# Gate-weighted candidate mixing and its reduction moved wholly onto the Vector engine in a recurrent kernel

A Trainium2 kernel in raw Bass, reviewed for correctness before it was run.

## The reference

~~~python
import numpy as np
import jax
import jax.numpy as jnp
def _softmax(x, axis=-1):
    return jax.nn.softmax(x, axis=axis)
def _gelu(x):
    return jax.nn.gelu(x, approximate=True)
def _silu(x):
    return jax.nn.silu(x)
def _sigmoid(x):
    return jax.nn.sigmoid(x)
def _layernorm(x, axis=-1, eps=1e-05):
    m = jnp.mean(x, axis=axis, keepdims=True)
    v = jnp.var(x, axis=axis, keepdims=True)
    return (x - m) / jnp.sqrt(v + eps)
def _scatter_add(tgt, idx, src, axis=0):
    return tgt.at[idx].add(src)
def _segment_sum(src, seg, n):
    return jax.ops.segment_sum(src, seg, n)
kernel_name = 'mk_rec_standalone_d1_rec_r8_b27c3e'
def setup_inputs(seed: int=0):
    np.random.seed(seed)
    _w = jnp.asarray
    def _rec_inputs():
        import jax
        import jax.numpy as jnp
        _rk = jax.random.key(seed)
        r_x = -0.000392918 + 0.999932 * jax.random.normal(jax.random.fold_in(_rk, 1), (2048, 256, 32), jnp.float32)
        r_y = jax.random.uniform(jax.random.fold_in(_rk, 2), (2048, 256), jnp.float32, 0.0, 0.999998)
        r_error0 = jax.random.uniform(jax.random.fold_in(_rk, 3), (2048,), jnp.float32, 0.0, 0.999706)
        r_gate0 = jax.random.uniform(jax.random.fold_in(_rk, 4), (2048, 8), jnp.float32, 0.0, 0.241025)
        return (r_x, r_y, r_error0, r_gate0)
    r_x, r_y, r_error0, r_gate0 = _rec_inputs()
    def _L0_rec_setup():
        import jax, jax.numpy as jnp
        import numpy as np
        MEM, C, S, T_TRAJ, D_IN, H, ENC = (20, 8, 32, 24, 32, 16, 64)
        B, T = (256, 256)
        def _lstm_cell(xt, h, c, wih, whh, b):
            g = xt @ wih + h @ whh + b
            i, f, gg, o = jnp.split(g, 4, axis=1)
            c = jax.nn.sigmoid(f) * c + jax.nn.sigmoid(i) * jnp.tanh(gg)
            h = jax.nn.sigmoid(o) * jnp.tanh(c)
            return (h, c)
        def _clamp01(t):
            return jax.nn.relu(t) - jax.nn.relu(t - 1.0)
        def _forward(x, y, error0, gate0, We, Ue, be, Wx, Ws, bk, enc_w1, enc_b1, enc_w2, enc_b2, gate_w, gate_b, lstm_wih1, lstm_whh1, lstm_b1, lstm_wih2, lstm_whh2, lstm_b2):
            b = x.shape[0]
            mem0 = jnp.zeros((b, MEM, T_TRAJ + 1), x.dtype).at[:, :, -1].set(0.5)
            zS = jnp.zeros((b, S), x.dtype)
            zH = jnp.zeros((b, H), x.dtype)
            carry0 = (zS, error0, gate0, mem0, zH, zH, zH, zH)
            def step(carry, xy):
                xt, yt = xy
                st, err, gs, mem, h1, c1, h2, c2 = carry
                encoded = jnp.tanh(xt @ We + st @ Ue + be)
                new_state = jnp.tanh(jnp.einsum('bd,cds->bcs', xt, Wx) + jnp.einsum('bs,cst->bct', st, Ws) + bk)
                inp = jnp.concatenate([encoded, err[:, None]], axis=1)
                mem = jnp.concatenate([inp[:, None, :], mem[:, :-1, :]], axis=1)
                a = jax.nn.relu(mem.reshape(b, -1) @ enc_w1 + enc_b1)
                agent_in = jax.nn.relu(a @ enc_w2 + enc_b2)
                h1, c1 = _lstm_cell(agent_in, h1, c1, lstm_wih1, lstm_whh1, lstm_b1)
                h2, c2 = _lstm_cell(h1, h2, c2, lstm_wih2, lstm_whh2, lstm_b2)
                gate = jax.nn.softmax(h2 @ gate_w + gate_b, axis=1)
                theta = _clamp01(jnp.mean(jnp.abs(mem[:, :10, -1]), axis=1) * 2.5)[:, None]
                gate = gate * theta + gs * (1.0 - theta)
                st = jnp.einsum('bc,bcs->bs', gate, new_state)
                pred = _clamp01(st[:, -1])
                err = pred - yt
                return ((st, err, gate, mem, h1, c1, h2, c2), pred)
            _, preds = jax.lax.scan(step, carry0, (jnp.swapaxes(x, 0, 1), jnp.swapaxes(y, 0, 1)))
            return jnp.swapaxes(preds, 0, 1)
        key = jax.random.key(seed)
        ks = jax.random.split(key, 16)
        rn = lambda k, shape, s: jax.random.normal(k, shape, jnp.float32) * s
        return {'x': jax.random.normal(ks[0], (B, T, D_IN), jnp.float32), 'y': jax.random.uniform(ks[1], (B, T), dtype=jnp.float32), 'error0': jax.random.uniform(ks[2], (B,), dtype=jnp.float32), 'gate0': jax.nn.softmax(jax.random.uniform(ks[3], (B, C), dtype=jnp.float32), axis=1), 'We': rn(ks[4], (D_IN, T_TRAJ), 0.15), 'Ue': rn(ks[5], (S, T_TRAJ), 0.15), 'be': jnp.zeros((T_TRAJ,), jnp.float32), 'Wx': rn(ks[6], (C, D_IN, S), 0.15), 'Ws': rn(ks[7], (C, S, S), 0.15), 'bk': jnp.zeros((C, S), jnp.float32), 'enc_w1': rn(ks[8], (MEM * (T_TRAJ + 1), ENC), 0.05), 'enc_b1': jnp.zeros((ENC,), jnp.float32), 'enc_w2': rn(ks[9], (ENC, H), 0.1), 'enc_b2': jnp.zeros((H,), jnp.float32), 'gate_w': rn(ks[10], (H, C), 0.2), 'gate_b': jnp.zeros((C,), jnp.float32), 'lstm_wih1': rn(ks[11], (H, 4 * H), 0.2), 'lstm_whh1': rn(ks[12], (H, 4 * H), 0.2), 'lstm_b1': jnp.zeros((4 * H,), jnp.float32), 'lstm_wih2': rn(ks[13], (H, 4 * H), 0.2), 'lstm_whh2': rn(ks[14], (H, 4 * H), 0.2), 'lstm_b2': jnp.zeros((4 * H,), jnp.float32)}
    _L0_rec_all = _L0_rec_setup()
    _L0_rec_in = {k: v for k, v in _L0_rec_all.items() if k in ('We', 'Ue', 'be', 'Wx', 'Ws', 'bk', 'enc_w1', 'enc_b1', 'enc_w2', 'enc_b2', 'gate_w', 'gate_b', 'lstm_wih1', 'lstm_whh1', 'lstm_b1', 'lstm_wih2', 'lstm_whh2', 'lstm_b2')}
    del _L0_rec_all
    return {'r_x': r_x, 'r_y': r_y, 'r_error0': r_error0, 'r_gate0': r_gate0, 'L0_rec_We': _L0_rec_in['We'], 'L0_rec_Ue': _L0_rec_in['Ue'], 'L0_rec_be': _L0_rec_in['be'], 'L0_rec_Wx': _L0_rec_in['Wx'], 'L0_rec_Ws': _L0_rec_in['Ws'], 'L0_rec_bk': _L0_rec_in['bk'], 'L0_rec_enc_w1': _L0_rec_in['enc_w1'], 'L0_rec_enc_b1': _L0_rec_in['enc_b1'], 'L0_rec_enc_w2': _L0_rec_in['enc_w2'], 'L0_rec_enc_b2': _L0_rec_in['enc_b2'], 'L0_rec_gate_w': _L0_rec_in['gate_w'], 'L0_rec_gate_b': _L0_rec_in['gate_b'], 'L0_rec_lstm_wih1': _L0_rec_in['lstm_wih1'], 'L0_rec_lstm_whh1': _L0_rec_in['lstm_whh1'], 'L0_rec_lstm_b1': _L0_rec_in['lstm_b1'], 'L0_rec_lstm_wih2': _L0_rec_in['lstm_wih2'], 'L0_rec_lstm_whh2': _L0_rec_in['lstm_whh2'], 'L0_rec_lstm_b2': _L0_rec_in['lstm_b2']}
def reference(r_x, r_y, r_error0, r_gate0, L0_rec_We, L0_rec_Ue, L0_rec_be, L0_rec_Wx, L0_rec_Ws, L0_rec_bk, L0_rec_enc_w1, L0_rec_enc_b1, L0_rec_enc_w2, L0_rec_enc_b2, L0_rec_gate_w, L0_rec_gate_b, L0_rec_lstm_wih1, L0_rec_lstm_whh1, L0_rec_lstm_b1, L0_rec_lstm_wih2, L0_rec_lstm_whh2, L0_rec_lstm_b2):
    import jax
    import jax.numpy as jnp
    def _L0_rec_ref(x, y, error0, gate0, We, Ue, be, Wx, Ws, bk, enc_w1, enc_b1, enc_w2, enc_b2, gate_w, gate_b, lstm_wih1, lstm_whh1, lstm_b1, lstm_wih2, lstm_whh2, lstm_b2):
        import jax, jax.numpy as jnp
        import numpy as np
        MEM, C, S, T_TRAJ, D_IN, H, ENC = (20, 8, 32, 24, 32, 16, 64)
        B, T = (256, 256)
        def _lstm_cell(xt, h, c, wih, whh, b):
            g = xt @ wih + h @ whh + b
            i, f, gg, o = jnp.split(g, 4, axis=1)
            c = jax.nn.sigmoid(f) * c + jax.nn.sigmoid(i) * jnp.tanh(gg)
            h = jax.nn.sigmoid(o) * jnp.tanh(c)
            return (h, c)
        def _clamp01(t):
            return jax.nn.relu(t) - jax.nn.relu(t - 1.0)
        def _forward(x, y, error0, gate0, We, Ue, be, Wx, Ws, bk, enc_w1, enc_b1, enc_w2, enc_b2, gate_w, gate_b, lstm_wih1, lstm_whh1, lstm_b1, lstm_wih2, lstm_whh2, lstm_b2):
            b = x.shape[0]
            mem0 = jnp.zeros((b, MEM, T_TRAJ + 1), x.dtype).at[:, :, -1].set(0.5)
            zS = jnp.zeros((b, S), x.dtype)
            zH = jnp.zeros((b, H), x.dtype)
            carry0 = (zS, error0, gate0, mem0, zH, zH, zH, zH)
            def step(carry, xy):
                xt, yt = xy
                st, err, gs, mem, h1, c1, h2, c2 = carry
                encoded = jnp.tanh(xt @ We + st @ Ue + be)
                new_state = jnp.tanh(jnp.einsum('bd,cds->bcs', xt, Wx) + jnp.einsum('bs,cst->bct', st, Ws) + bk)
                inp = jnp.concatenate([encoded, err[:, None]], axis=1)
                mem = jnp.concatenate([inp[:, None, :], mem[:, :-1, :]], axis=1)
                a = jax.nn.relu(mem.reshape(b, -1) @ enc_w1 + enc_b1)
                agent_in = jax.nn.relu(a @ enc_w2 + enc_b2)
                h1, c1 = _lstm_cell(agent_in, h1, c1, lstm_wih1, lstm_whh1, lstm_b1)
                h2, c2 = _lstm_cell(h1, h2, c2, lstm_wih2, lstm_whh2, lstm_b2)
                gate = jax.nn.softmax(h2 @ gate_w + gate_b, axis=1)
                theta = _clamp01(jnp.mean(jnp.abs(mem[:, :10, -1]), axis=1) * 2.5)[:, None]
                gate = gate * theta + gs * (1.0 - theta)
                st = jnp.einsum('bc,bcs->bs', gate, new_state)
                pred = _clamp01(st[:, -1])
                err = pred - yt
                return ((st, err, gate, mem, h1, c1, h2, c2), pred)
            _, preds = jax.lax.scan(step, carry0, (jnp.swapaxes(x, 0, 1), jnp.swapaxes(y, 0, 1)))
            return jnp.swapaxes(preds, 0, 1)
        return _forward(x, y, error0, gate0, We, Ue, be, Wx, Ws, bk, enc_w1, enc_b1, enc_w2, enc_b2, gate_w, gate_b, lstm_wih1, lstm_whh1, lstm_b1, lstm_wih2, lstm_whh2, lstm_b2)
    y = _L0_rec_ref(r_x, r_y, r_error0, r_gate0, L0_rec_We, L0_rec_Ue, L0_rec_be, L0_rec_Wx, L0_rec_Ws, L0_rec_bk, L0_rec_enc_w1, L0_rec_enc_b1, L0_rec_enc_w2, L0_rec_enc_b2, L0_rec_gate_w, L0_rec_gate_b, L0_rec_lstm_wih1, L0_rec_lstm_whh1, L0_rec_lstm_b1, L0_rec_lstm_wih2, L0_rec_lstm_whh2, L0_rec_lstm_b2)
    return y
_drawn_inputs = setup_inputs
def setup_inputs(seed=0):
    import zlib
    import numpy as np
    out = dict(_drawn_inputs(seed))
    spreads = {'L0_rec_be': (0.0, 2.0),
     'L0_rec_bk': (0.0, 0.1),
     'L0_rec_enc_b1': (0.0, 2.0),
     'L0_rec_enc_b2': (0.0, 2.0),
     'L0_rec_gate_b': (0.0, 0.1),
     'L0_rec_lstm_b1': (0.0, 2.0),
     'L0_rec_lstm_b2': (0.0, 0.1)}
    factors = {'r_y': 8.0,
     'r_error0': 57.372,
     'L0_rec_We': 7.459,
     'L0_rec_Ue': 8.0,
     'L0_rec_enc_w1': 7.445,
     'L0_rec_enc_w2': 4.673,
     'L0_rec_lstm_whh1': 13.785}
    for name, (base, spread) in spreads.items():
        noise = np.random.default_rng([zlib.crc32(name.encode()), seed]).standard_normal(out[name].shape)
        drawn = base * np.exp(spread * noise) if base else spread * noise
        out[name] = jnp.asarray(drawn.astype(out[name].dtype))
    for name, factor in factors.items():
        out[name] = (out[name] * factor).astype(out[name].dtype)
    return out
~~~

## The kernel before

This version passed the check below.

Parts that the change does not touch are left out, as marked.

~~~python
from contextlib import ExitStack
import numpy as np
import concourse.bass as bass
import concourse.mybir as mybir
from concourse.alu_op_type import AluOpType as ALU
FP32, FP16 = mybir.dt.float32, mybir.dt.float16
ACT = mybir.ActivationFunctionType
AX = mybir.AxisListType.X
BATCH, STEPS, D_IN = 2048, 256, 32
MEM, C, S, TRAJ, H, ENC = 20, 8, 32, 24, 16, 64
P = 128
GROUPS = 4
TILES = BATCH // P // GROUPS
GB = TILES * P
INP = TRAJ + 1
NS = C * S
PER_TILE = 5
HT = MEM // PER_TILE
HROWS = PER_TILE * INP
WINDOW = 10
LOOPS = (STEPS - 1) // PER_TILE
FIRST_SLOT = PER_TILE - 1
DEPTH = 5
XROWS = 3 * D_IN + 2
AHEAD_A, AHEAD_B = 3, 2
TABLE = 2 * MEM + 2
PARTS = 3
OUT_AT = 256
CELL_IN = TILES * H
MIX_V = 2
assert 1 + LOOPS * PER_TILE == STEPS and HT * PER_TILE == MEM
def recurrent_kernel(nc, x_t, y, error0, gate0, w, ident_c, columns_c, out):
    ctx = ExitStack()
    with ctx:
        def sb(name, shape, dt=FP32):
            return ctx.enter_context(nc.sbuf_tensor(name, shape, dt))
        def sem(name):
            return ctx.enter_context(nc.semaphore(name))
        ident = sb("ident", [P, P])
        ident16 = sb("ident16", [P, P], FP16)
        columns = sb("columns", [P, 2])
        row_scale0, err_rows = (columns[:, c:c + 1] for c in range(2))
        w_x = sb("w_x", [P, NS + TRAJ], FP16)
        w_s = sb("w_s", [P, NS + TRAJ], FP16)
        bias_low = sb("bias_low", [P, NS + TRAJ], FP16)
        enc1_table = sb("enc1_table", [P, TABLE, 2, ENC], FP16)
        now_stage = sb("now_stage", [P, 2, ENC])
        now_parts = sb("now_parts", [P, 2, ENC], FP16)
        w_now = sb("w_now", [P, ENC], FP16)
        w_enc2 = sb("w_enc2", [P, 2 * H])
        enc1_bias = sb("enc1_bias", [P, 1])
        enc2_bias = sb("enc2_bias", [CELL_IN, 1])
        cell_w = [sb(f"cell_w{n}", [P, TILES, 4 * H]) for n in range(2)]
        gate_w = sb("gate_w", [CELL_IN, TILES, C])
        CELL_COLS = TILES * 4 * H
        ROW_COLS = 2 * CELL_COLS + TILES * C
        bias_row = sb("bias_row", [1, ROW_COLS])
        bias_parts = sb("bias_parts", [2, ROW_COLS], FP16)
        bias_low_row = sb("bias_low_row", [1, ROW_COLS], FP16)
        ones16 = sb("ones16", [2, P], FP16)
        ones = sb("ones", [P, TILES])
        ys = sb("ys", [P, BATCH // P, STEPS])
        preds = ys
        err_ring = sb("err_ring", [P, BATCH // P, WINDOW])
        x_a = sb("x_a", [AHEAD_A * D_IN, BATCH])
        xh_a = sb("xh_a", [AHEAD_A * D_IN, BATCH], FP16)
        xl_a = sb("xl_a", [AHEAD_A * D_IN, BATCH], FP16)
        x_b = sb("x_b", [AHEAD_B * D_IN, BATCH])
        xh_b = sb("xh_b", [AHEAD_B * D_IN, BATCH], FP16)
        xl_b = sb("xl_b", [AHEAD_B * D_IN, BATCH], FP16)
        xs = sb("xs", [P, PER_TILE, BATCH], FP16)
        hist = sb("hist", [P, 2, HT, BATCH], FP16)
        w_hist = sb("w_hist", [P, PER_TILE, HT, 2, ENC], FP16)
        state_t = sb("state_t", [P, GROUPS, GB], FP16)
        enc = sb("enc", [P, GROUPS, TILES, INP])
# ... lines 76 to 81 left out
        gates = [sb(f"gates{n}", [P, GROUPS, TILES, 5, H]) for n in range(2)]
        added = [sb(f"added{n}", [P, GROUPS, TILES, 2, H]) for n in range(2)]
        tanh_c = [sb(f"tanh_c{n}", [P, GROUPS, TILES, H]) for n in range(2)]
        cand = sb("cand", [P, GROUPS, TILES, S, C])
        mixed = sb("mixed", [P, 2, TILES, S, C])
        staged = cand[:, :, :, :, :].rearrange("p g j s c -> p (g j s c)")
        x_stage = staged[:, 0:NS + TRAJ]
        s_stage = staged[:, NS + TRAJ:2 * (NS + TRAJ)]
        enc1_stage = staged[:, 2 * (NS + TRAJ):2 * (NS + TRAJ) + MEM * ENC].rearrange("p (m e) -> p m e", e=ENC)
        pred_now = sb("pred_now", [P, GROUPS, TILES])
        state = sb("state", [P, GROUPS, TILES, S])
        state_parts = sb("state_parts", [P, GROUPS, TILES, PARTS, S], FP16)
        peak = sb("peak", [P, GROUPS, TILES])
        logit = sb("logit", [P, GROUPS, TILES, C])
        expd = sb("expd", [P, GROUPS, TILES, C])
        total = sb("total", [P, GROUPS, TILES])
        share = sb("share", [P, GROUPS, TILES])
        weighted = sb("weighted", [P, GROUPS, TILES, C])
        fresh = sb("fresh", [P, GROUPS, TILES, C])
        gate = sb("gate", [P, GROUPS, TILES, C])
        err_sum = sb("err_sum", [P, GROUPS, TILES])
        theta = sb("theta", [P, GROUPS, TILES])
        one_theta = sb("one_theta", [P, GROUPS, TILES])
        kept = sb("kept", [P, GROUPS, TILES, C])
        cand_ps = ctx.enter_context(nc.psum_tensor("cand_ps", [P, TILES * NS], FP32))
        a_ps = [ctx.enter_context(nc.psum_tensor(f"a_ps{n}", [P, 512], FP32)) for n in range(2)]
        chain = [ctx.enter_context(nc.psum_tensor(f"chain{g}", [P, 512], FP32)) for g in range(GROUPS)]
        s_load, s_zero, s_fix, s_prep = sem("s_load"), sem("s_zero"), sem("s_fix"), sem("s_prep")
        s_out = sem("s_out")
        s_xa, s_xb = sem("s_xa_loaded"), sem("s_xb_loaded")
        s_xha, s_xla = sem("s_xa_high"), sem("s_xa_low")
        s_xhb, s_xlb = sem("s_xb_high"), sem("s_xb_low")
        s_xs = [sem(f"s_xs_slot{u}") for u in range(PER_TILE)]
        s_wh = [sem(f"s_w_hist_slot{u}") for u in range(PER_TILE)]
        s_hist = [sem(f"s_hist_group{g}") for g in range(GROUPS)]
        (q_encps, q_enc, q_encl, q_inpps, q_inp, q_aps, q_a, q_candps, q_cand) = (
            sem(f"q_{n}") for n in ("encps", "enc", "encl", "inpps", "inp", "aps", "a",
                                    "candps", "cand"))
        (q_errsum, q_theta, q_onetheta, q_kept, q_pred, q_err, q_errh, q_ring, q_predout) = (
            sem(f"q_{n}") for n in ("errsum", "theta", "onetheta", "kept", "pred", "err", "errh",
                                    "ring", "predout"))
        q_cps, q_gates, q_added, q_cell, q_tanhc, q_h, q_hps, q_ht = (
            [sem(f"q_{n}{c}") for c in range(2)]
            for n in ("cps", "gates", "added", "cell", "tanhc", "h", "hps", "ht"))
        (q_cinps, q_cin, q_hnext, q_logps, q_peak, q_logit, q_exp, q_total, q_share, q_fresh,
         q_gate, q_mixv, q_mixp, q_sumv, q_sump, q_sh, q_sl, q_stps, q_st) = (
            sem(f"q_{n}") for n in ("cinps", "cin", "hnext", "logps", "peak", "logit", "exp",
                                    "total", "share", "fresh", "gate", "mixv", "mixp", "sumv",
                                    "sump", "sh", "sl", "stps", "st"))
        block = ctx.enter_context(nc.Block())
        def over_s(t, g, j):
            n = j.stop - j.start
            return t[:, g, j, :].rearrange("p j (o c) -> p j o c", o=1).to_broadcast([P, n, S, C])
        def slot_of(u):
            return u % PER_TILE
        def entry_of(u):
            return (1 + u) % PER_TILE
        def run_phases(eng, phase, turn_start=None):
            items = [None] * DEPTH
            for p in range(GROUPS):
                items = [(p, p + 1, -1)] + items[:DEPTH - 1]
                phase(items, None)
            with eng.Fori(0, LOOPS) as turn:
                base = eng.snap(turn * (GROUPS * PER_TILE))
                extra = turn_start(turn) if turn_start else None
                items = [(g, eng.snap(base + (g + 1)), -1) for g in reversed(range(GROUPS))]
                for u in range(PER_TILE):
                    for g in range(GROUPS):
                        n = eng.snap(base + (GROUPS * (u + 1) + g + 1))
                        items = [(g, n, u)] + items[:DEPTH - 1]
                        phase(items, extra)
            items = [(g, GROUPS * (STEPS - 1) + g + 1, -1) for g in reversed(range(GROUPS))]
            for p in range(DEPTH - 1):
                items = [None] + items[:DEPTH - 1]
                phase(items, "end")
        def load_by(eng):
            def load(dst, src):
                eng.dma_start(dst, src).then_inc(s_load, 16)
                loads[0] += 16
            return load
        loads = [0]
        @block.sync
        def _(sp):
            load = load_by(sp)
            load(ident[:, :], ident_c)
            load(columns[:, :], columns_c)
            load(gate[:, :, :, :], gate0.rearrange("(g j p) c -> p g j c", g=GROUPS, p=P))
            load(x_b[0:D_IN, :], x_t[0:D_IN, :])
            load(x_a[:, :], x_t[D_IN:D_IN * (1 + AHEAD_A), :])
            load(ys[:, :, :], y.rearrange("(n p) t -> p n t", p=P))
            sp.wait_ge(s_zero, ZEROED)
            for q in range(PARTS):
                rows = slice(32 * q, 32 * q + 32)
                load(x_stage[rows, 0:NS].rearrange("d (c s) -> d c s", c=C),
                     w["Wx"].rearrange("c d s -> d c s"))
# ... lines 177 to 184 left out
            for s in range(PER_TILE):
                rows = slice(INP * s, INP * s + INP)
                load(enc1_stage[rows, s + 1:MEM, :], ages[:, 1:MEM - s, :])
                if s:
# ... lines 189 to 191 left out
            for half in range(2):
                rows = slice(ENC * half, ENC * half + ENC)
                load(w_enc2[rows, H * half:H * half + H], w["enc_w2"])
                load(enc1_bias[rows, :], w["enc_b1"].rearrange("(e o) -> e o", o=1))
# ... lines 196 to 203 left out
            def spread(high, low, row, slot):
                rows = slice(D_IN * row, D_IN * row + D_IN)
                for r, part in enumerate((high, low, high)):
                    sp.dma_start(xs[D_IN * r:D_IN * r + D_IN, slot, :], part[rows, :])\
# ... lines 208 to 228 left out
            def phase(items, extra):
# ... lines 230 to 232 left out
                if extra is not None:
# ... lines 234 to 248 left out
                    if g == 1 and u == 3:
                        sp.wait_ge(s_xla, fours + 8)
                        for v in range(AHEAD_A):
                            spread(xh_a, xl_a, v, v)
                rows = slice(INP * entry_of(u), INP * entry_of(u) + INP)
                if extra is None:
                    at = GB * g
# ... lines 256 to 270 left out
        def _(pe):
# ... lines 272 to 289 left out
            def encoded(item, extra):
                g, n, u = item
                pe.wait_ge(q_st, n)
                x_wait(item, extra)
                cols = slice(NS, NS + TRAJ)
                cand_or_enc(chain[g], cols, TRAJ, x_of(slot_of(u), g), XROWS, w_x, lambda j: j == 0)
                cand_or_enc(chain[g], cols, TRAJ, state_of(g), PARTS * S, w_s, lambda j: False)\
                    .then_inc(q_encps, 1)
            def candidates_x(item, before, extra):
# ... lines 299 to 301 left out
                x_wait(item, extra)
                cand_or_enc(cand_ps, slice(0, NS), NS, x_of(slot_of(u), g), XROWS, w_x,
                            lambda j: j % 2 == 0)
            def candidates_s(item):
                g, n, u = item
                pe.wait_ge(q_st, n)
                cand_or_enc(cand_ps, slice(0, NS), NS, state_of(g), PARTS * S, w_s,
                            lambda j: False).then_inc(q_candps, 1)
            def history_waits(item, before, extra):
# ... lines 311 to 380 left out
            def state_transposes(item):
                g, n, u = item
                pe.wait_ge(q_sl, n)
                for j in range(TILES):
                    last = nc.tensor.transpose(parts16(g)[0:PARTS * S, P * j:P * j + P],
                                               state_parts[:, g, j, :, :].rearrange("p r f -> p (r f)"),
                                               ident16[:, :])
                last.then_inc(q_stps, 1)
            def turn_start(turn):
                x_count = [pe.snap(turn * 48 + 48)] * FIRST_SLOT + [pe.snap(turn * 48 + 96)]
# ... lines 391 to 433 left out
        def _(act):
# ... lines 435 to 439 left out
            for r in range(TILES):
                j = 2 * (r % 2) + r // 2
                top, low = slice(H * r, H * r + H), slice(CELL_IN + H * r, CELL_IN + H * r + H)
                load(enc2_bias[top, :], w["enc_b2"].rearrange("(e o) -> e o", o=1))
                cell_weights(cell_w[0][top, j, :], w["lstm_wih1"])
# ... lines 445 to 477 left out
            def candidates(item):
                g, n, u = item
                act.wait_ge(q_candps, n)
                nc.scalar.activation(cand[:, g, :, :, :].rearrange("p j s c -> p (j s c)"),
                                     cand_ps[:, :], ACT.Tanh).then_inc(q_cand, 1)
            def cell_gates(item, c):
# ... lines 484 to 498 left out
            def take_hidden(item, c):
                g, n, u = item
                rows = slice(CELL_IN * (1 - c), CELL_IN * (1 - c) + CELL_IN)
                act.wait_ge(q_hps[c], n)
                nc.scalar.activation(cell_in[1][rows, g, :], chain[g][rows, 0:P], ACT.Copy)\
                    .then_inc(q_ht[c], 1)
            def next_hidden(item):
                g, n, u = item
                act.wait_ge(q_ht[0], n)
                rows = slice(CELL_IN, 2 * CELL_IN)
                nc.scalar.activation(cell_in[0][rows, g, :], cell_in[1][rows, g, :], ACT.Copy)\
                    .then_inc(q_hnext, 1)
# ... lines 511 to 543 left out
        def _(dve):
            V = nc.vector
# ... lines 546 to 560 left out
            V.memset(hist[:, :, :, :].rearrange("p a k b -> p (a k b)").bitcast(FP32), 0.0)
            V.memset(state_t[:, :, :], 0.0).then_inc(q_st, GROUPS)
            dve.wait_ge(q_st, GROUPS)
            dve.wait_ge(s_load, LOADS)
            steps = [0]
            def link(ins):
                steps[0] += 1
                ins.then_inc(s_prep, 1)
                dve.wait_ge(s_prep, steps[0])
            def by_source(stage):
                return stage.rearrange("p (c s) -> p s c", c=C)
            def high_parts(high, stage, rows):
                V.tensor_copy(high[rows, 0:NS].rearrange("p (s c) -> p s c", c=C),
                              by_source(stage[rows, 0:NS]))
                link(V.tensor_copy(high[rows, NS:], stage[rows, NS:]))
            high_parts(w_s, s_stage, slice(0, PARTS * S))
            high_parts(w_x, x_stage, slice(0, P))
            for low, high, stage, rows in ((w_s, w_s, s_stage, slice(64, 96)),
                                           (bias_low, w_x, x_stage, slice(96, P)),
                                           (w_x, w_x, x_stage, slice(64, 96))):
                V.tensor_tensor(low[rows, 0:NS].rearrange("p (s c) -> p s c", c=C),
                                by_source(stage[rows, 0:NS]),
# ... lines 583 to 592 left out
            for n, scale in enumerate((row_scale0, 0.5)):
                link(V.tensor_scalar(cell_w[n][:, :, :], cell_w[n][:, :, :], scale, None, ALU.mult))
                link(V.tensor_scalar(cell_w[n][:, :, 0:3 * H], cell_w[n][:, :, 0:3 * H], 0.5, None, ALU.mult))
            link(V.tensor_scalar(gate_w[:, :, :], gate_w[:, :, :], 0.5, None, ALU.mult))
            rows = bias_row[0:1, 0:2 * CELL_COLS].rearrange("p (j o) -> p j o", o=4 * H)
            link(V.tensor_scalar(rows[:, :, 0:3 * H], rows[:, :, 0:3 * H], 0.5, None, ALU.mult))
            link(V.tensor_copy(bias_parts[0:1, :], bias_row[0:1, :]))
            link(V.tensor_tensor(bias_low_row[0:1, :], bias_row[0:1, :], bias_parts[0:1, :], ALU.subtract))
            link(V.tensor_copy(ident16[:, :], ident[:, :]))
            V.tensor_scalar(hist[:, 0, :, :].rearrange("p k b -> p (k b)"),
                            hist[:, 0, :, :].rearrange("p k b -> p (k b)"),
                            err_rows, None, ALU.add).then_inc(s_prep, 1)
            assert steps[0] == PREP_PARTS
            first_error = err_ring[:, :, 0].rearrange("p (g j) -> p g j", g=GROUPS)
            V.tensor_copy(enc[:, :, :, TRAJ], first_error).then_inc(s_prep, 1)
            V.tensor_copy(enc_parts[:, :, :, 0, TRAJ], first_error).then_inc(s_prep, 1)
            V.tensor_copy(enc_parts[:, :, :, 2, TRAJ], first_error).then_inc(s_prep, 1)
            dve.wait_ge(s_prep, PREP_ALL)
            for place, before_first in enumerate((q_errh, q_ring, q_gate)):
                V.tensor_copy(share[:, place, :], ones[:, :]).then_inc(before_first, GROUPS)
            def error_sum(item):
                g, n, u = item
                dve.wait_ge(q_ring, n)
                V.tensor_reduce(err_sum[:, g, :], err_ring[:, TILES * g:TILES * g + TILES, :], AX,
                                ALU.add, apply_absolute_value=True).then_inc(q_errsum, 1)
            def thetas(item):
                g, n, u = item
                dve.wait_ge(q_errsum, n)
                V.tensor_scalar(theta[:, g, :], err_sum[:, g, :], 2.5 / WINDOW, 1.0, ALU.mult, ALU.min)\
                    .then_inc(q_theta, 1)
            def entry_low(item):
                g, n, u = item
                dve.wait_ge(q_enc, n)
                dve.wait_ge(q_errh, n)
                V.tensor_tensor(enc_parts[:, g, :, 1, :], enc[:, g, :, :], enc_parts[:, g, :, 0, :],
                                ALU.subtract).then_inc(q_encl, 1)
            def cell_terms(item, c):
                g, n, u = item
                dve.wait_ge(q_gates[c], n)
                V.scalar_tensor_tensor(added[c][:, g, :, :, :], gates[c][:, g, :, 1:3, :], 1.0,
                                       gates[c][:, g, :, 3:5, :], ALU.add, ALU.mult)\
                    .then_inc(q_added[c], 1)
            def cell_value(item, c):
                g, n, u = item
                dve.wait_ge(q_added[c], n)
                V.scalar_tensor_tensor(gates[c][:, g, :, 4, :], added[c][:, g, :, 1, :], 0.5,
                                       added[c][:, g, :, 0, :], ALU.mult, ALU.add).then_inc(q_cell[c], 1)
            def new_hidden(item, c):
                g, n, u = item
                dve.wait_ge(q_tanhc[c], n)
                V.scalar_tensor_tensor(h[c][:, g, :, :], gates[c][:, g, :, 0, :], 1.0,
                                       tanh_c[c][:, g, :, :], ALU.add, ALU.mult).then_inc(q_h[c], 1)
            def over_c(t, g):
                return t[:, g, :].rearrange("p (j o) -> p j o", o=1).to_broadcast([P, TILES, C])
            def logits_of(g):
                return chain[g][:, OUT_AT:OUT_AT + TILES * C].rearrange("p (j c) -> p j c", c=C)
            def peaks(item):
                g, n, u = item
                dve.wait_ge(q_logps, n)
                V.tensor_reduce(peak[:, g, :], logits_of(g), AX, ALU.max).then_inc(q_peak, 1)
            def below_peak(item):
                g, n, u = item
                dve.wait_ge(q_peak, n)
                V.tensor_tensor(logit[:, g, :, :], logits_of(g), over_c(peak, g), ALU.subtract)\
                    .then_inc(q_logit, 1)
            def totals(item):
                g, n, u = item
                dve.wait_ge(q_exp, n)
                V.tensor_reduce(total[:, g, :], expd[:, g, :, :], AX, ALU.add).then_inc(q_total, 1)
            def weighted_by_theta(item):
                g, n, u = item
                dve.wait_ge(q_exp, n)
                V.tensor_tensor(weighted[:, g, :, :], expd[:, g, :, :], over_c(theta, g), ALU.mult)
            def shares(item):
                g, n, u = item
                dve.wait_ge(q_total, n)
                V.reciprocal(share[:, g, :], total[:, g, :]).then_inc(q_share, 1)
            def fresh_gate(item):
                g, n, u = item
                dve.wait_ge(q_share, n)
                V.tensor_tensor(fresh[:, g, :, :], weighted[:, g, :, :], over_c(share, g), ALU.mult)\
                    .then_inc(q_fresh, 1)
            def new_gate(item):
                g, n, u = item
                dve.wait_ge(q_fresh, n)
                dve.wait_ge(q_kept, n)
                V.tensor_tensor(gate[:, g, :, :], fresh[:, g, :, :], kept[:, g, :, :], ALU.add)\
                    .then_inc(q_gate, 1)
            def mix(item):
                g, n, u = item
                dve.wait_ge(q_gate, n + GROUPS)
                j = slice(0, MIX_V)
                V.tensor_tensor(mixed[:, g % 2, j, :, :], cand[:, g, j, :, :], over_s(gate, g, j), ALU.mult)\
                    .then_inc(q_mixv, 1)
            def sum_own(item):
                g, n, u = item
                dve.wait_ge(q_mixv, n)
                V.tensor_reduce(state[:, g, 0:MIX_V, :], mixed[:, g % 2, 0:MIX_V, :, :], AX, ALU.add)\
                    .then_inc(q_sumv, 1)
            def sum_pool(item):
                g, n, u = item
                dve.wait_ge(q_mixp, n)
                V.tensor_reduce(state[:, g, MIX_V:TILES, :], mixed[:, g % 2, MIX_V:TILES, :, :], AX, ALU.add)\
                    .then_inc(q_sump, 1)
            def state_high(item):
                g, n, u = item
                dve.wait_ge(q_sump, n)
                twice = state[:, g, :, :].rearrange("p j (o s) -> p j o s", o=1).to_broadcast([P, TILES, 2, S])
                V.tensor_copy(state_parts[:, g, :, 0:PARTS:2, :], twice).then_inc(q_sh, 1)
            def state_low(item):
                g, n, u = item
                dve.wait_ge(q_sh, n)
                V.tensor_tensor(state_parts[:, g, :, 1, :], state[:, g, :, :], state_parts[:, g, :, 0, :],
                                ALU.subtract).then_inc(q_sl, 1)
            def prediction(item):
                g, n, u = item
                dve.wait_ge(q_sump, n)
                V.tensor_scalar(pred_now[:, g, :], state[:, g, :, S - 1], 1.0, 0.0, ALU.min, ALU.max)\
                    .then_inc(q_pred, 1)
            def state_take(item):
                g, n, u = item
                dve.wait_ge(q_stps, n)
                rows = slice(0, PARTS * S)
                V.tensor_copy(state_t[rows, g, :], chain[g][:, :].bitcast(FP16)[rows, 0:GB]).then_inc(q_st, 1)
            def phase(items, extra):
                if items[2]:
                    cell_terms(items[2], 1)
                if items[0]:
                    entry_low(items[0])
                if items[2]:
                    cell_value(items[2], 1)
                if items[3]:
                    sum_own(items[3])
                if items[2]:
                    new_hidden(items[2], 1)
                if items[3]:
                    sum_pool(items[3])
                if items[1]:
                    cell_terms(items[1], 0)
                if items[3]:
                    state_high(items[3])
                if items[1]:
                    cell_value(items[1], 0)
                if items[3]:
                    state_low(items[3])
                if items[1]:
                    thetas(items[1])
                if items[2]:
                    peaks(items[2])
                if items[1]:
                    new_hidden(items[1], 0)
                if items[2]:
                    below_peak(items[2])
                if items[3]:
                    prediction(items[3])
                    state_take(items[3])
                if items[2]:
                    totals(items[2])
                    weighted_by_theta(items[2])
                    shares(items[2])
                    fresh_gate(items[2])
                    new_gate(items[2])
                if items[0]:
                    error_sum(items[0])
                if items[2]:
                    mix(items[2])
            run_phases(dve, phase)
        @block.gpsimd
        def _(pool):
            G = nc.gpsimd
            pool.wait_ge(s_load, LOADS)
            G.tensor_copy(xh_b[0:D_IN, :], x_b[0:D_IN, :]).then_inc(s_xhb, 1)
            pool.wait_ge(s_xhb, 1)
            G.tensor_tensor(xl_b[0:D_IN, :], x_b[0:D_IN, :], xh_b[0:D_IN, :], ALU.subtract).then_inc(s_xlb, 1)
            def x_high(dst, src, k, done):
                cols = slice(512 * k, 512 * k + 512)
                parts = src.shape[0]
                G.tensor_tensor(dst[:, cols], src[:, cols], ones[0:parts, 0:1].to_broadcast([parts, 512]),
                                ALU.mult).then_inc(done, 1)
            def x_low(dst, src, high, k, done):
                cols = slice(512 * k, 512 * k + 512)
                G.tensor_tensor(dst[:, cols], src[:, cols], high[:, cols], ALU.subtract).then_inc(done, 1)
            for k in range(4):
                x_high(xh_a, x_a, k, s_xha)
            for k in range(4):
                pool.wait_ge(s_xha, k + 1)
                x_low(xl_a, x_a, xh_a, k, s_xla)
            pool.wait_ge(s_xb, 16)
            pool.wait_ge(s_xs[FIRST_SLOT], 48)
            for k in range(4):
                x_high(xh_b, x_b, k, s_xhb)
            for k in range(4):
                pool.wait_ge(s_xhb, k + 2)
                x_low(xl_b, x_b, xh_b, k, s_xlb)
            pool.wait_ge(s_prep, PREP_ALL)
            def kept_share(item):
                g, n, u = item
                pool.wait_ge(q_theta, n)
                G.tensor_tensor(one_theta[:, g, :], ones[:, :], theta[:, g, :], ALU.subtract)\
                    .then_inc(q_onetheta, 1)
            def kept_gate(item):
                g, n, u = item
                pool.wait_ge(q_onetheta, n)
                G.tensor_tensor(kept[:, g, :, :], gate[:, g, :, :],
                                one_theta[:, g, :].rearrange("p (j o) -> p j o", o=1)
                                .to_broadcast([P, TILES, C]), ALU.mult).then_inc(q_kept, 1)
            def mix(item):
                g, n, u = item
                pool.wait_ge(q_gate, n + GROUPS)
                j = slice(MIX_V, TILES)
                G.tensor_tensor(mixed[:, g % 2, j, :, :], cand[:, g, j, :, :], over_s(gate, g, j), ALU.mult)\
                    .then_inc(q_mixp, 1)
            def place(item, extra):
                g, n, u = item
                if extra is None:
                    return 0, 1
                if extra == "end":
                    return STEPS - 1, STEPS % WINDOW
                step, odd, even = extra[:3]
                after = u + 2
                return step + (u + 1), (odd + after if after < PER_TILE else even + (after - PER_TILE))
            def new_error(item, extra):
                g, n, u = item
                tiles = slice(TILES * g, TILES * g + TILES)
                step, ring = place(item, extra)
                pool.wait_ge(q_pred, n)
                pred = pred_now[:, g, :].rearrange("p (j o) -> p j o", o=1)
                G.tensor_tensor(enc[:, g, :, TRAJ:INP], pred, ys[:, tiles, bass.ds(step, 1)], ALU.subtract)\
                    .then_inc(q_err, 1)
            def error_high(item):
                g, n, u = item
                pool.wait_ge(q_err, n)
                twice = enc[:, g, :, TRAJ:INP].to_broadcast([P, TILES, 2])
                every = ones[:, :].rearrange("p (j o) -> p j o", o=1).to_broadcast([P, TILES, 2])
                G.tensor_tensor(enc_parts[:, g, :, 0:PARTS:2, TRAJ], twice, every, ALU.mult)\
                    .then_inc(q_errh, 1)
            def keep_results(item, extra):
                g, n, u = item
                tiles = slice(TILES * g, TILES * g + TILES)
                step, ring = place(item, extra)
                pred = pred_now[:, g, :].rearrange("p (j o) -> p j o", o=1)
                G.tensor_copy(preds[:, tiles, bass.ds(step, 1)], pred).then_inc(q_predout, 1)
                G.tensor_copy(err_ring[:, tiles, bass.ds(ring, 1)], enc[:, g, :, TRAJ:INP])\
                    .then_inc(q_ring, 1)
            def turn_start(turn):
                step = pool.snap(turn * PER_TILE)
                odd = pool.snap((turn % 2) * PER_TILE)
                even = pool.snap((turn + 1) % 2 * PER_TILE)
                loaded = pool.snap(turn * 16 + 16)
                fours = pool.snap(turn * 4)
                spreads = pool.snap(turn * 48 + 48)
                return step, odd, even, loaded, fours, spreads
            def x_parts(new, extra):
                k, n, u = new
                step, odd, even, loaded, fours, spreads = extra
                if u == 1:
                    if k == 0:
                        pool.wait_ge(s_xa, loaded)
                        for v in range(AHEAD_A):
                            pool.wait_ge(s_xs[v], spreads)
                    x_high(xh_a, x_a, k, s_xha)
                elif u == 2:
                    pool.wait_ge(s_xha, fours + (k + 5))
                    x_low(xl_a, x_a, xh_a, k, s_xla)
                elif u == 3:
                    if k == 0:
                        pool.wait_ge(s_xb, loaded + 16)
                        for v in range(AHEAD_B):
                            pool.wait_ge(s_xs[AHEAD_A + v], spreads + 48 * v)
                    x_high(xh_b, x_b, k, s_xhb)
                elif u == 4:
                    pool.wait_ge(s_xhb, fours + (k + 6))
                    x_low(xl_b, x_b, xh_b, k, s_xlb)
            def phase(items, extra):
                if items[3]:
                    error_high(items[3])
                if items[2]:
                    mix(items[2])
                if items[0]:
                    kept_share(items[0])
                    kept_gate(items[0])
                if items[3]:
                    keep_results(items[3], extra)
                if items[2]:
                    new_error(items[2], extra)
                if items[0] and extra:
                    x_parts(items[0], extra)
            run_phases(pool, phase, turn_start)
ZEROED = 4
LOADS = 16 * (2 + 3 * 2 + 3 * 2 + 2 * 2 + (2 * PER_TILE - 1) + 2 + 4 + TILES * (1 + 4 * 2 + 2 * 2 + 2) + 5)
PREP_PARTS = 2 + 3 + 2 * 3 + 2 + 4 + 1 + 1 + 2 + 1
PREP_ALL = PREP_PARTS + 4
WEIGHTS = ("We", "Ue", "be", "Wx", "Ws", "bk", "enc_w1", "enc_b1", "enc_w2", "enc_b2", "gate_w",
           "gate_b", "lstm_wih1", "lstm_whh1", "lstm_b1", "lstm_wih2", "lstm_whh2", "lstm_b2")
def kernel(**inputs):
    import concourse.bacc as bacc
    from concourse.bass_utils import run_bass_kernel_spmd
    nc = bacc.Bacc("TRN2", target_bir_lowering=False, num_devices=1)
    arrays = {}
    def give(name, a):
        a = np.ascontiguousarray(a)
        arrays["in_" + name] = a
        return nc.dram_tensor("in_" + name, a.shape, mybir.dt.from_np(a.dtype), kind="ExternalInput").ap()
    x = np.asarray(inputs["r_x"])
    x_t = give("x_t", np.transpose(x, (1, 2, 0)).reshape(STEPS * D_IN, BATCH))
    y = give("y", inputs["r_y"])
    error0 = give("error0", inputs["r_error0"])
    gate0 = give("gate0", inputs["r_gate0"])
    w = {n: give(n, inputs[f"L0_rec_{n}"]) for n in WEIGHTS}
    row = np.arange(P)
    columns = np.zeros((P, 2), np.float32)
    columns[:, 0] = np.where(row < CELL_IN, 1.0, 0.5)
    columns[:, 1] = np.where((row % INP == INP - 1) & (row < HROWS), 0.5, 0.0)
    ident_c = give("ident_c", np.eye(P, dtype=np.float32))
    columns_c = give("columns_c", columns)
    out = nc.dram_tensor("preds_out", (BATCH, STEPS), FP32, kind="ExternalOutput").ap()
    recurrent_kernel(nc, x_t, y, error0, gate0, w, ident_c, columns_c, out)
    result = run_bass_kernel_spmd(nc, [arrays], core_ids=[0])
    return result.results[0]["preds_out"]
~~~

## The change

The mixing of the eight candidate states by the gate was split by batch tile, half on the Vector engine and half on GpSimd, with a separate reduction for each half. This version sets `MIX_V = TILES`, so one Vector multiply and one Vector reduction cover all four tiles of a group. The GpSimd `mix`, the second reduction `sum_pool` and the semaphores `q_mixp` and `q_sump` go away. `state_high` and `prediction` now wait on `q_sumv`, which leaves GpSimd with the error, kept-gate and input-splitting work.

~~~diff
--- before.py
+++ after.py
@@ -26,9 +26,9 @@
 TABLE = 2 * MEM + 2
 PARTS = 3
 OUT_AT = 256
 CELL_IN = TILES * H
-MIX_V = 2
+MIX_V = TILES
 assert 1 + LOOPS * PER_TILE == STEPS and HT * PER_TILE == MEM
 def recurrent_kernel(nc, x_t, y, error0, gate0, w, ident_c, columns_c, out):
     ctx = ExitStack()
     with ctx:
@@ -123,12 +123,12 @@
         q_cps, q_gates, q_added, q_cell, q_tanhc, q_h, q_hps, q_ht = (
             [sem(f"q_{n}{c}") for c in range(2)]
             for n in ("cps", "gates", "added", "cell", "tanhc", "h", "hps", "ht"))
         (q_cinps, q_cin, q_hnext, q_logps, q_peak, q_logit, q_exp, q_total, q_share, q_fresh,
-         q_gate, q_mixv, q_mixp, q_sumv, q_sump, q_sh, q_sl, q_stps, q_st) = (
+         q_gate, q_mixv, q_sumv, q_sh, q_sl, q_stps, q_st) = (
             sem(f"q_{n}") for n in ("cinps", "cin", "hnext", "logps", "peak", "logit", "exp",
-                                    "total", "share", "fresh", "gate", "mixv", "mixp", "sumv",
-                                    "sump", "sh", "sl", "stps", "st"))
+                                    "total", "share", "fresh", "gate", "mixv", "sumv",
+                                    "sh", "sl", "stps", "st"))
         block = ctx.enter_context(nc.Block())
         def over_s(t, g, j):
             n = j.stop - j.start
             return t[:, g, j, :].rearrange("p j (o c) -> p j o c", o=1).to_broadcast([P, n, S, C])
@@ -688,16 +688,11 @@
                 g, n, u = item
                 dve.wait_ge(q_mixv, n)
                 V.tensor_reduce(state[:, g, 0:MIX_V, :], mixed[:, g % 2, 0:MIX_V, :, :], AX, ALU.add)\
                     .then_inc(q_sumv, 1)
-            def sum_pool(item):
-                g, n, u = item
-                dve.wait_ge(q_mixp, n)
-                V.tensor_reduce(state[:, g, MIX_V:TILES, :], mixed[:, g % 2, MIX_V:TILES, :, :], AX, ALU.add)\
-                    .then_inc(q_sump, 1)
             def state_high(item):
                 g, n, u = item
-                dve.wait_ge(q_sump, n)
+                dve.wait_ge(q_sumv, n)
                 twice = state[:, g, :, :].rearrange("p j (o s) -> p j o s", o=1).to_broadcast([P, TILES, 2, S])
                 V.tensor_copy(state_parts[:, g, :, 0:PARTS:2, :], twice).then_inc(q_sh, 1)
             def state_low(item):
                 g, n, u = item
@@ -705,9 +700,9 @@
                 V.tensor_tensor(state_parts[:, g, :, 1, :], state[:, g, :, :], state_parts[:, g, :, 0, :],
                                 ALU.subtract).then_inc(q_sl, 1)
             def prediction(item):
                 g, n, u = item
-                dve.wait_ge(q_sump, n)
+                dve.wait_ge(q_sumv, n)
                 V.tensor_scalar(pred_now[:, g, :], state[:, g, :, S - 1], 1.0, 0.0, ALU.min, ALU.max)\
                     .then_inc(q_pred, 1)
             def state_take(item):
                 g, n, u = item
@@ -724,10 +719,8 @@
                 if items[3]:
                     sum_own(items[3])
                 if items[2]:
                     new_hidden(items[2], 1)
-                if items[3]:
-                    sum_pool(items[3])
                 if items[1]:
                     cell_terms(items[1], 0)
                 if items[3]:
                     state_high(items[3])
@@ -795,14 +788,8 @@
                 pool.wait_ge(q_onetheta, n)
                 G.tensor_tensor(kept[:, g, :, :], gate[:, g, :, :],
                                 one_theta[:, g, :].rearrange("p (j o) -> p j o", o=1)
                                 .to_broadcast([P, TILES, C]), ALU.mult).then_inc(q_kept, 1)
-            def mix(item):
-                g, n, u = item
-                pool.wait_ge(q_gate, n + GROUPS)
-                j = slice(MIX_V, TILES)
-                G.tensor_tensor(mixed[:, g % 2, j, :, :], cand[:, g, j, :, :], over_s(gate, g, j), ALU.mult)\
-                    .then_inc(q_mixp, 1)
             def place(item, extra):
                 g, n, u = item
                 if extra is None:
                     return 0, 1
@@ -865,10 +852,8 @@
                     x_low(xl_b, x_b, xh_b, k, s_xlb)
             def phase(items, extra):
                 if items[3]:
                     error_high(items[3])
-                if items[2]:
-                    mix(items[2])
                 if items[0]:
                     kept_share(items[0])
                     kept_gate(items[0])
                 if items[3]:
~~~

## The check

The check is the build for the chip, then a run in the instruction-level simulator with its race detector on. The run must end, and the outputs must be finite and agree with the reference within bounds. The ways it can end:

A. it passes
B. a data race: two accesses to the same memory (SBUF, PSUM or DRAM) that nothing orders, a PSUM bank conflict among them
C. a semaphore race: a wait that different increments can meet, or an increment or clear that is not ordered with a wait and can change what the wait sees
D. deadlock or hang: instructions wait on each other for ever, whether the build finds the cycle, the simulator stops, or the run times out
E. NaN or inf turns up in an output or on the way
F. wrong values: finite, but they differ from the reference by more than the check allows
G. a read of memory that was never written or still holds another tile's data, or an access out of bounds
H. the build refuses the kernel: no space, an operand or instruction that the hardware rules do not allow, or a check of the builder such as low-precision accumulation
I. the chip stops the program with an error

## The review, before the run

The main risk is an ordering that the removed semaphores supplied silently. GpSimd used to wait on `q_gate` inside `mix`. The Vector engine used to wait on `q_mixp` inside `sum_pool`.

**Coverage of the data.** `TILES` = 2048/128/4 = 4, so `slice(0, MIX_V)` is 0:4. `mix` writes all of `mixed[:, g % 2]`, and `sum_own` writes all of `state[:, g]`. No part of `state` is left unwritten. The operands keep three free dimensions, only with 4 tiles instead of 2.

**Counts.** `q_sumv` rises by one per item from `sum_own`, and items number from 1 to 1024. `state_high` and `prediction` wait for `n` after `sum_own` of the same item, in the same phase. `q_mixv` for that item comes from the previous phase. The semaphore tuple has 17 targets and 17 names.

**`mixed` reuse.** `mix` of item k writes slot `g % 2`, last read by `sum_own` of k-2 one phase earlier. `state_high` has already waited for `q_sumv` of k-2.

**`cand`.** One ACT instruction writes all four tiles of a group. The Vector `mix` already read tiles 0:2 behind the same `q_gate` chain, so tiles 2:4 are equally covered. For overwriting, `candidates` of n+4 needs `q_candps`. PE gives that only after `q_st` reaches n+4, which is `state_take` of n, later on the Vector queue than `mix` and `sum_own` of n.

**`gate` read by `kept_gate`.** This place deserves the least trust, because GpSimd no longer waits on `q_gate`. For item m it needs `new_gate` of m-4. `kept_share` waits `q_theta` for m. The Vector engine issues `thetas(items[1])` for m three phases after `new_gate` of m-4. In between, `mix` of m-4 waited on `q_gate` itself, so the write had completed. The overwrite by `new_gate` of m waits `q_kept`. For the first four items, `gate` comes from the load behind `s_load`.

**`kept`, `one_theta`, `theta`.** The same `q_theta` wait shows that `new_gate` of m-4 has read `kept`. `new_gate` had itself waited for `q_kept`, so the older `kept_gate` has finished with `one_theta`. It also shows that `kept_share` of m-4 has read `theta` before `thetas` of m rewrites it.

**`pred_now`.** `prediction` of m overwrites what `new_error` and `keep_results` of m-4 read. `error_sum` of m waits `q_ring` for m. With the initial 4 increments, that needs `keep_results` of m-4. The `preds` copy precedes the `err_ring` copy on the same queue, and the old `q_mixp` path relied on the same queue order.

**`enc`, `enc_parts`, `err_ring`.** `new_error` still waits `q_pred`, which follows `entry_low` and `error_sum` of that item. `error_high` still waits `q_err` and stood before the removed `mix`. `keep_results` follows both.

**Input staging.** `x_parts` runs after `kept_share` and `new_error` of its phase. What GpSimd knows of the other engines there is at least as late as the removed `q_gate` wait gave, so SP's reliance on `s_xla` is not weakened.

**Deadlock.** GpSimd in phase p needs `q_theta` and `q_pred` from Vector phase p+1. Vector phase p+1 needs `q_errh` and `q_ring` from GpSimd phase p. `error_high` comes before the `q_theta` wait in GpSimd's phase. `thetas` comes before `error_sum` in the Vector phase. `q_kept` comes from GpSimd phase p-1. There is no cycle, and two cross-engine waits were removed.

**Draining phases.** With `items[0]` empty, GpSimd has only `error_high`, `keep_results` and `new_error`, each behind `q_err` or `q_pred`.

**Same-engine reads.** The Trainium skill's "VectorE: DVE Perf Modes" page says queue order alone does not make a read after write safe. Here multiply to reduce waits `q_mixv`, and reduce to `state_high` and to `prediction` waits `q_sumv`.

**Numerics.** The products are the same fp32 multiplies and the reduction over C is unchanged per tile.

What remains is a stale use of `q_mixp` or `q_sump` in the omitted lines. That would stop the build with a name error, but every visible use is gone.

A 93%, B 3%, C 0.5%, D 1%, E 0.3%, F 0.7%, G 0.3%, H 1%, I 0.2%.

Forecast: A

## The result

The version passed the check. It also gave the right result on a Trainium2 chip.

## Why

The change removes two instructions per item and two semaphores. The multiply and the reduction now share one queue, so the question is what other accesses the two removed waits were ordering.

**The wait GpSimd lost.** Call the first phase 0. In phase p, `items[k]` then has n = p+1-k. The old GpSimd `mix` in phase p waited for `q_gate` to reach (p-1)+4 = p+3.

In the same phase `kept_share` waits `pool.wait_ge(q_theta, n)` with n = p+1. The Vector engine raises that in its phase p+1, because `thetas` takes `items[1]`. In its phase p the Vector `mix` had already waited `dve.wait_ge(q_gate, n + GROUPS)` for the same count p+3. So `q_theta` implies what the removed wait gave.

This covers `gate`. `kept_gate` of m reads what `new_gate` of m-4 wrote in Vector phase m-3, and `thetas` of m runs in phase m. In the other direction, `new_gate` of m waits `dve.wait_ge(q_kept, n)` before overwriting. In the last phases `items[0]` is empty, and GpSimd is held by `q_err` and `q_pred`.

**The wait the Vector engine lost.** `sum_pool` of n ran in Vector phase n+2 and waited for the GpSimd `mix` of GpSimd phase n+1. Earlier in that Vector phase, `entry_low(items[0])` handles item n+3 and waits `dve.wait_ge(q_errh, n)`.

After the four initial increments, n+3 means `error_high` of n-1. That is in GpSimd phase n+1, in the place just before the removed `mix`. The Vector engine therefore still learns how far GpSimd has come.

In the draining phases, where `entry_low` is absent, `pred_now` is covered by `error_sum`. It ran for each item m behind `q_ring`, which needs `keep_results` of m-4.

**New single-engine chain.** `mix` raises `q_mixv`, `sum_own` waits for it and raises `q_sumv`, and `state_high` and `prediction` both wait `dve.wait_ge(q_sumv, n)`. `mixed` has two slots. `mix` of k writes in phase k+1, while `sum_own` of k-2 ran in phase k and its completion was awaited by `state_high` there.

**`cand` reuse.** PE starts the state half of item n+4 behind `pe.wait_ge(q_st, n)`. That count needs `state_take` of n, whose chain through `q_stps`, `q_sl`, `q_sh`, `q_sumv` and `q_mixv` ends at `mix` of n. Tiles 2 and 3, formerly read on GpSimd, are now inside that chain.

**Progress.** In code order, GpSimd phase p has `error_high`, then `kept_share`, then `keep_results`. Vector phase p+1 has `entry_low`, then `thetas`, then `error_sum`. `entry_low` waits for `error_high`, `kept_share` waits for `thetas`, and `error_sum` waits for `keep_results`. Each holder stands ahead of the next waiter, so these three waits close no cycle.

**Small slips that would break it (not run).**
- Dropping `sum_pool` with `MIX_V` still 2 would leave `state[:, g, 2:4, :]` unwritten, and `state_high` would read it.
- Dropping the `q_ring` wait in `error_sum` would leave its read of `err_ring` unordered with `keep_results` of four items earlier.
- Leaving one wait on `q_sump` would fail the build on an undefined name.

**What stays open.** The passing run and the right result on the chip show that the whole gave right values in those runs. They do not isolate which wait carries each ordering; that is read from the code. The omitted lines were not traced. No timing is shown, so nothing here says whether the move is faster.

## On a chip

A simulator pass alone would leave open how the engines really overlap. The Trainium skill's "GPSIMD Engine Reference" says that consecutive Pool instructions are not a barrier between its cores, and its Vector page reports stale same-engine reads without a semaphore. Here `q_mixv` and `q_sumv` stand between the dependent instructions touched by the change, `q_onetheta` stands between the two GpSimd instructions that followed the removed `mix`, and the chip run gave the right result.

## The review in hindsight

The forecast was right. The deciding step was the one on `gate`: "`mix` of m-4 waited on `q_gate` itself, so the write had completed", joined to the `q_theta` wait of `kept_share`. It shows that the removed GpSimd wait was already implied.

The other direction was argued buffer by buffer, and a shorter proof was missed. `entry_low` stands earlier in the same Vector phase and waits on `q_errh`, which places GpSimd just before the old `mix`. For the phases where `items[0]` is present, that settles how far GpSimd has come in one step.

The input-staging line, "at least as late as the removed `q_gate` wait gave", was stated without its count. The count is thetas in Vector phase p+1 against new_gate in phase p, and it bears the claim out.

For `pred_now` the review leaned on queue order between the two copies in `keep_results`. It said so openly, and it correctly noted that the old path had the same reliance.

## What to carry to other kernels

When work moves from one engine to another and its semaphores go, list what each removed wait also told the waiting engine. For each, find a remaining wait that implies it, counting phases with numbers. Check this in both directions, and again in the phases at the ends of the pipeline where some items are absent. Between dependent instructions now on one Vector queue, keep a semaphore wait, since the skill reports that queue order alone can give stale reads.
